# A change to a kernel

A Trainium2 kernel in Tile. Each change is traced through the code before it is run; then its result is given, and at the end why.

## The inputs

From the reference program:

~~~python
kernel_name = 'mk_xattn_ffn_d2_seqx_r8_b64c0d'
~~~

The reference program's inputs, by name, type and shape:

~~~text
x: float32 [16, 128, 256]
fside_S2_0: float32 [128]
ctx_2048: float32 [16, 128, 256]
L0_xattn_k: float32 [16, 256]
L0_ffn_W: float32 [256, 256]
L0_ffn_bias: float32 [256]
L0_ffn_rw1: float32 [64, 256]
L0_ffn_rb1: float32 [64]
L0_ffn_rw2: float32 [32, 64]
L0_ffn_rb2: float32 [32]
L0_ffn_A: float32 [16, 16, 256]
L0_ffn_B: float32 [16, 256, 16]
L0_ffn_gates: float32 [16]
L1_xattn_wq: float32 [256, 256]
L1_xattn_bq: float32 [256]
L1_xattn_wkv: float32 [512, 256]
L1_xattn_bkv: float32 [512]
L1_xattn_wp: float32 [256, 256]
L1_xattn_bp: float32 [256]
L1_ffn_router_w: float32 [32, 256]
L1_ffn_expert_bias: float32 [32]
L1_ffn_gate_w: float32 [32, 128, 256]
L1_ffn_up_w: float32 [32, 128, 256]
L1_ffn_down_w: float32 [32, 256, 128]
L1_ffn_shared_gate_w: float32 [128, 256]
L1_ffn_shared_up_w: float32 [128, 256]
L1_ffn_shared_down_w: float32 [256, 128]
~~~

## The kernel

This version passes the check below.

~~~python
from contextlib import ExitStack
import concourse.bass as bass
import concourse.tile as tile
from concourse import mybir
from concourse.masks import make_identity
from concourse._compat import with_exitstack
F32 = mybir.dt.float32
U32 = mybir.dt.uint32
I32 = mybir.dt.int32
ET = mybir.EngineType
AF = mybir.ActivationFunctionType
ALU = mybir.AluOpType
AX = mybir.AxisListType
P = 128
B = 16
S = 128
D = 256
NC2 = D // P
NH = 8
NF = S // NH
G = 4
NG = B // G
GT = G * S
E0, R0 = 16, 16
RH = 64
HEADS, DH = 16, 16
HW = 32
E1, TOPK, HID = 32, 4, 128
T = B * S
NDYN = T * TOPK // P - 1
NBLK = E1 + NDYN
RB = T // P
NRB = E1 * RB + 1
ZB = 4
XW = D + 2
NO_ROW = 2 * T * TOPK
EPS = 1e-5
ROUND = 12582912.0
RSQRT_BITS = float(0x5F3759DF)
@with_exitstack
def kernel_body(
    ctx: ExitStack,
    tc: tile.TileContext,
    x,
    ctxT,
    kpad,
    skip,
    rw1T,
    rb1,
    rw2T,
    rb2,
    gates,
    AT,
    WT,
    BT,
    bias0,
    wq,
    bq,
    wkvT,
    bk,
    bv,
    wp,
    bp,
    rwT,
    ebias,
    moe_w,
    out,
):
    nc = tc.nc
    V, A, PE, GP = nc.vector, nc.scalar, nc.tensor, nc.gpsimd
    keep = ctx.enter_context(tc.tile_pool(name="keep", bufs=1))
    psum = {}
    def open_psum(name, **banks):
        if psum:
            psum.pop("pool").__exit__(None, None, None)
        pool = tc.tile_pool(name=name, bufs=1, space=bass.MemoryType.PSUM, reuse_waits="tile")
        psum.update(pool=pool, tiles=pool.__enter__(), banks=banks)
    def bank(tag, name):
        return psum["tiles"].tile([P, 512], F32, tag=tag, name=name, bufs=psum["banks"][tag])
    def ps_a(name):
        return bank("a", name)
    def ps_b(name):
        return bank("b", name)
    def ps_c(name):
        return bank("c", name)
    open_psum("ps_conv", a=4, b=2, c=2)
    flip = [0]
    def evacuate(dst, src):
        flip[0] ^= 1
        if flip[0]:
            V.tensor_copy(dst, src)
        else:
            A.copy(dst, src)
    ident = keep.tile([P, P], F32, name="ident")
    make_identity(nc, ident)
    flipped = keep.tile([P, P], F32, name="flipped")
    GP.memset(flipped, 0.0)
    GP.affine_select(
        out=flipped, in_=flipped, compare_op=ALU.not_equal, fill=1.0,
        base=1 - P, pattern=[[1, P]], channel_multiplier=1,
    )
    minus_round = keep.tile([P, 1], F32, name="minus_round")
    GP.memset(minus_round, -ROUND)
    iota_u = keep.tile([P, E1], U32, name="iota_u")
    GP.iota(iota_u, pattern=[[1, E1]], base=0, channel_multiplier=0)
    iota_f = keep.tile([P, E1], F32, name="iota_f")
    V.tensor_copy(iota_f, iota_u)
    tri = keep.tile([P, P], F32, name="tri")
    GP.memset(tri, 1.0)
    GP.affine_select(
        out=tri, in_=tri, compare_op=ALU.is_gt, fill=0.0,
        base=0, pattern=[[1, P]], channel_multiplier=-1,
    )
    ones = keep.tile([P, P], F32, name="ones")
    GP.memset(ones, 1.0)
    upto = keep.tile([E1, 2, E1], F32, name="upto")
    GP.memset(upto, 1.0)
    GP.affine_select(
        out=upto[:, 0, :], in_=upto[:, 0, :], compare_op=ALU.is_ge, fill=0.0,
        base=0, pattern=[[1, E1]], channel_multiplier=-1,
    )
    V.tensor_copy(upto[:, 1, :], ident[:E1, :E1])
    row0 = keep.tile([P, E1], F32, name="row0")
    V.tensor_scalar(row0, iota_f, float(T), None, ALU.mult)
    full = keep.tile([P, RB - 1], F32, name="full")
    V.tensor_scalar(full, iota_f[:, 1:RB], float(P), None, ALU.mult)
    part_u = keep.tile([P, 1], U32, name="part_u")
    GP.iota(part_u, pattern=[[0, 1]], base=0, channel_multiplier=1)
    part_f = keep.tile([P, 1], F32, name="part_f")
    V.tensor_copy(part_f, part_u)
    def layernorm_stats(src, n, pool, name):
        mv = pool.tile([P, n, 2], F32, tag="ln_mv", name=f"mv_{name}")
        for j in range(n):
            st = pool.tile([P, 6], F32, tag="ln_st", name=f"st_{name}_{j}", bufs=4)
            V.bn_stats(st, src[:, j, :])
            V.bn_aggr(mv[:, j, :], st)
        hv = pool.tile([P, n], F32, tag="ln_hv", name=f"hv_{name}")
        V.tensor_scalar(hv, mv[:, :, 1], EPS, None, ALU.add)
        rs = pool.tile([P, n], F32, tag="ln_rs", name=f"rs_{name}")
        V.tensor_scalar(rs.bitcast(I32), hv.bitcast(I32), -0.5, RSQRT_BITS, ALU.mult, ALU.add)
        V.tensor_scalar(hv, hv, -0.5, None, ALU.mult)
        nb = pool.tile([P, n], F32, tag="ln_nb", name=f"nb_{name}")
        for _ in range(3):
            V.tensor_tensor(nb, rs, rs, ALU.mult)
            V.tensor_tensor(nb, nb, hv, ALU.mult)
            V.scalar_tensor_tensor(rs, nb, 1.5, rs, ALU.add, ALU.mult)
        V.scalar_tensor_tensor(nb, mv[:, :, 0], -1.0, rs, ALU.mult, ALU.mult)
        return rs, nb
    def normalize(dst, src, n, rs, nb):
        for j in range(n):
            A.activation(
                dst[:, j, :], src[:, j, :], AF.Identity, bias=nb[:, j : j + 1], scale=rs[:, j : j + 1]
            )
    def layernorm(dst, src, n, pool, name):
        rs, nb = layernorm_stats(src, n, pool, name)
        normalize(dst, src, n, rs, nb)
    def transpose_two(dst, src, j0, name, copy=None):
        pt = ps_b(f"pt_{name}_{j0}")
        ptv = pt.rearrange("p (j c s) -> p j c s", j=2, c=NC2)
        for j in range(2):
            for c in range(NC2):
                PE.transpose(ptv[:, j, c, :], src[:, j0 + j, c * P : (c + 1) * P], ident)
        (copy or evacuate)(dst[:, :, j0 : j0 + 2, :].rearrange("p c j s -> p j c s"), ptv)
    def transpose_pair(dst, src, name):
        for j0 in range(0, src.shape[1], 2):
            transpose_two(dst, src, j0, name)
    def quantize(dst, src, n, pool, name):
        am = pool.tile([P, n], F32, tag="q_am", name=f"am_{name}")
        V.tensor_reduce(am, src, AX.X, ALU.max, apply_absolute_value=True)
        sc = pool.tile([P, n], F32, tag="q_sc", name=f"sc_{name}")
        V.tensor_scalar(sc, am, 1.0 / 127.0, 1e-8, ALU.mult, ALU.max)
        rs = pool.tile([P, n], F32, tag="q_rs", name=f"rsc_{name}")
        V.reciprocal(rs, sc)
        for j in range(n):
            V.tensor_scalar(dst[:, j, :], src[:, j, :], rs[:, j : j + 1], ROUND, ALU.mult, ALU.add)
        return sc
    def unquantize(dst, n, sc):
        for j in range(n):
            V.tensor_scalar(
                dst[:, j, :], dst[:, j, :], ROUND, sc[:, j : j + 1], ALU.subtract, ALU.mult
            )
    xs_dram = tc.dram_tile([NRB * P, XW], F32, name="xs_dram")
    ys_dram = tc.dram_tile([T * TOPK, D], F32, name="ys_dram")
    x1 = [keep.tile([P, G, D], F32, name=f"x1_{g}") for g in range(NG)]
    rows_i = keep.tile([P, B, TOPK], I32, name="rows_i")
    hit = keep.tile([P, B, E1], F32, name="hit")
    before = keep.tile([P, B + 1, E1], F32, name="before")
    V.memset(before[:, 0, :], 0.0)
    result_u = keep.tile([P, B, TOPK], U32, name="result_u")
    GP.iota(result_u, pattern=[[P * TOPK, B], [1, TOPK]], base=0, channel_multiplier=TOPK)
    mid_pool = tc.tile_pool(name="mid", bufs=1)
    mid = mid_pool.__enter__()
    kTs = [mid.tile([P, NC2, 2, GT], F32, name=f"kT_{i}") for i in range(2)]
    vas = [mid.tile([P, G, HEADS, HW], F32, name=f"va_{i}") for i in range(2)]
    cT = mid.tile([P, NC2, B, S], F32, name="cT")
    cTf = cT.rearrange("p c b s -> p c (b s)")
    wkv_sb = mid.tile([P, NC2, 2 * D], F32, name="wkv_sb")
    bv_bc = mid.tile([P, D], F32, name="bv_bc")
    with tc.tile_pool(name="conv", bufs=1) as cp:
        xs = []
        for g in range(NG):
            t = cp.tile([P, G, D], F32, name=f"xs_{g}")
            nc.sync.dma_start(t, x[g * G : (g + 1) * G].rearrange("b s d -> s b d"))
            xs.append(t)
        HB = B // 2
        for hf in range(2):
            cols = slice(hf * HB * S, (hf + 1) * HB * S)
            A.dma_start(cTf[:, :, cols], ctxT[:, cols].rearrange("(c p) t -> p c t", p=P))
        tt = cp.tile([P, NF, D], F32, name="tt")
        row = kpad.shape[1]
        for f in range(0, NF, 2):
            tr = cp.tile([P, 2, D], F32, tag="tr", name=f"tr_{f}", bufs=3)
            nc.sync.dma_start(tr, bass.AP(kpad.tensor, f * row, [[1, P], [row, 2], [1, D]]))
            pt = ps_c(f"ptt_{f}")
            PE.matmul(pt, flipped, tr.rearrange("p f l -> p (f l)"), start=True, stop=True)
            evacuate(tt[:, f : f + 2, :].rearrange("p f l -> p (f l)"), pt)
        skip_bc = cp.tile([P, S], F32, name="skip_bc")
        A.dma_start(skip_bc, skip.partition_broadcast(P))
        def load(src, shape, name, pool=keep, eng=None):
            t = pool.tile(shape, F32, name=name)
            (eng or nc.sync).dma_start(t, src)
            return t
        chunked = "(c p) o -> p c o"
        nc.sync.dma_start(wkv_sb, wkvT.rearrange(chunked, p=P))
        bk_sb = load(bk, [P, NC2], "bk_sb")
        nc.sync.dma_start(bv_bc, bv.partition_broadcast(P))
        rw1_sb = load(rw1T.rearrange(chunked, p=P), [P, NC2, RH], "rw1_sb")
        rb1_sb = load(rb1, [RH, 1], "rb1_sb")
        rw2_sb = load(rw2T, [RH, E0], "rw2_sb")
        rb2_bc = load(rb2.partition_broadcast(P), [P, E0], "rb2_bc")
        gates_bc = load(gates.partition_broadcast(P), [P, E0], "gates_bc")
        at_sb = load(AT.rearrange(chunked, p=P), [P, NC2, E0 * R0], "at_sb")
        wt_sb = load(WT.rearrange(chunked, p=P), [P, NC2, D], "wt_sb")
        bt_sb = load(BT.rearrange(chunked, p=P), [P, NC2, D], "bt_sb")
        bias0_bc = load(bias0.partition_broadcast(P), [P, D], "bias0_bc")
        bq_sb = load(bq, [P, NC2], "bq_sb")
        bp_bc = load(bp.partition_broadcast(P), [P, D], "bp_bc")
        rw_sb = load(rwT.rearrange(chunked, p=P), [P, NC2, E1], "rw_sb")
        eb_bc = load(ebias.partition_broadcast(P), [P, E1], "eb_bc")
        rbg = keep.tile([P, E0], F32, name="rbg")
        GP.tensor_tensor(rbg, rb2_bc, gates_bc, ALU.add)
        odd = cp.tile([P, 1], U32, name="odd")
        V.tensor_scalar(odd, part_u, DH, None, ALU.bitwise_and)
        kq = keep.tile([P, 2], F32, name="kq")
        V.tensor_scalar(kq[:, 1:2], odd, 0.25 / DH, None, ALU.mult)
        V.tensor_scalar(kq[:, 0:1], kq[:, 1:2], -1.0, 0.25, ALU.mult, ALU.add)
        bkq = keep.tile([P, NC2, 2], F32, name="bkq")
        for i in range(2):
            V.tensor_scalar(bkq[:, :, i], bk_sb, kq[:, i : i + 1], None, ALU.mult)
        zero = cp.tile([P, 2 * XW], F32, name="zero")
        GP.memset(zero, 0.0)
        for e in range(E1):
            rows = xs_dram[e * T : e * T + ZB * P]
            nc.sync.dma_start(
                rows.rearrange("(m p n) d -> p m (n d)", p=P, n=2),
                zero.unsqueeze(1).to_broadcast([P, ZB // 2, 2 * XW]),
            )
        nc.sync.dma_start(xs_dram[E1 * T :], zero[:, :XW])
        vT = cp.tile([P, NC2, B, S], F32, name="vT")
        for g in range(NG):
            xn = cp.tile([P, G, D], F32, tag="xn1", name=f"xn1_{g}", bufs=2)
            layernorm(xn, xs[g], G, cp, f"a{g}")
            transpose_pair(vT[:, :, g * G : (g + 1) * G, :], xn, f"v{g}")
        oT = cp.tile([P, NC2, B, S], F32, name="oT")
        cube = [P, HB, NH, NH]
        for hf in range(2):
            bs = slice(hf * HB, (hf + 1) * HB)
            for f in range(NF):
                ch = slice(f * NH, (f + 1) * NH)
                kv = []
                for c in range(NC2):
                    t = cp.tile([P, 512], F32, tag=f"kv{c}", name=f"kv{c}_{hf}_{f}", bufs=3)
                    GP.tensor_tensor(
                        t.rearrange("p (b j i) -> p b j i", b=HB, j=NH),
                        vT[:, c, bs, ch].unsqueeze(2).to_broadcast(cube),
                        cT[:, c, bs, ch].unsqueeze(3).to_broadcast(cube),
                        ALU.mult,
                    )
                    kv.append(t)
                y = [ps_a(f"y{c}_{hf}_{f}") for c in range(NC2)]
                PE.matmul(y[0], tt[:, f, 0:P], kv[0], start=True, stop=True)
                PE.matmul(y[1], tt[:, f, P:D], kv[0], start=True, stop=False)
                PE.matmul(y[1], tt[:, f, 0:P], kv[1], start=False, stop=True)
                for c in range(NC2):
                    pr = cp.tile([P, 512], F32, tag="pr", name=f"pr{c}_{hf}_{f}", bufs=3)
                    prv = pr.rearrange("p (b j i) -> p b j i", b=HB, j=NH)
                    V.tensor_tensor(
                        prv,
                        y[c].rearrange("p (b j i) -> p b j i", b=HB, j=NH),
                        cT[:, c, bs, ch].unsqueeze(2).to_broadcast(cube),
                        ALU.mult,
                    )
                    V.tensor_reduce(oT[:, c, bs, ch], prv, AX.X, ALU.add)
            for c in range(NC2):
                flat = [P, HB, S]
                t1 = cp.tile(flat, F32, tag="sk1", name=f"sk1_{hf}_{c}", bufs=1)
                GP.tensor_tensor(t1, vT[:, c, bs, :], cT[:, c, bs, :], ALU.mult)
                GP.tensor_tensor(t1, t1, skip_bc.unsqueeze(1).to_broadcast(flat), ALU.mult)
                sk = cp.tile([P, HB * NF], F32, tag="sk", name=f"sk_{hf}_{c}", bufs=2)
                V.tensor_reduce(
                    sk, t1.rearrange("p b (f i) -> p (b f) i", i=NH), AX.X, ALU.add
                )
                t2 = cp.tile([P, HB * NF, NH], F32, tag="sk2", name=f"sk2_{hf}_{c}", bufs=1)
                GP.tensor_tensor(
                    t2,
                    cT[:, c, bs, :].rearrange("p b (f j) -> p (b f) j", j=NH),
                    sk.unsqueeze(2).to_broadcast([P, HB * NF, NH]),
                    ALU.mult,
                )
                ov = oT[:, c, bs, :].rearrange("p b (f j) -> p (b f) j", j=NH)
                GP.tensor_tensor(ov, ov, t2, ALU.add)
            for b0 in range(hf * HB, (hf + 1) * HB, 2):
                po = ps_b(f"po_{b0}")
                pov = po.rearrange("p (j c l) -> p j c l", j=2, c=NC2)
                for j in range(2):
                    for c in range(NC2):
                        PE.transpose(pov[:, j, c, :], oT[:, c, b0 + j, :], ident)
                g, j0 = divmod(b0, G)
                V.tensor_tensor(
                    x1[g][:, j0 : j0 + 2, :],
                    xs[g][:, j0 : j0 + 2, :],
                    po.rearrange("p (j d) -> p j d", j=2),
                    ALU.add,
                )
    sync_dep = mybir.DependencyInfo(mybir.DependencyClass.Sync, mybir.DependencyReason.DATA)
    scatters, results = [], []
    def apart(ins, group, done):
        tc.declare_no_dep(ins, group=group, reason="disjoint rows")
        tc.add_to_no_dep_group(group, ins)
        done.append(ins)
    def after(ins, done):
        for d in done:
            tc.add_manual_dep(ins, d.name, sync_dep, reason="rows of all")
    at_pool = tc.tile_pool(name="at", bufs=2, reuse_waits="tile")
    gw = at_pool.__enter__()
    rt_pool = tc.tile_pool(name="rt", bufs=2, side="right", reuse_waits="tile")
    rt = rt_pool.__enter__()
    for t in vas:
        GP.memset(t, 0.0)
        GP.memset(t[:, :, :, DH : DH + 1], 1.0)
    wsh = rt.tile([P, moe_w.shape[2]], F32, name="wsh", bufs=1)
    nc.sync.dma_start(wsh, moe_w[E1])
    acc = x1
    open_psum("ps_groups", s=3, b=2, v=1, c=2)
    def onehot(dst, idx, n, name):
        V.tensor_tensor(
            dst,
            iota_f[:, :n].unsqueeze(1).to_broadcast([P, G, n]),
            idx.unsqueeze(2).to_broadcast([P, G, n]),
            ALU.is_equal,
        )
    def top8(src, name, pool):
        n = src.shape[1]
        mx = pool.tile([P, n, 8], F32, tag="mx", name=f"mx_{name}")
        ix = pool.tile([P, n, 8], U32, tag="ix", name=f"ix_{name}")
        for j in range(n):
            V.max(mx[:, j, :], src[:, j, :])
            V.max_index(ix[:, j, :], mx[:, j, :], src[:, j, :])
        ixf = pool.tile([P, n, 8], F32, tag="ixf", name=f"ixf_{name}")
        V.tensor_copy(ixf, ix)
        return mx, ixf
    wdT = {nm: keep.tile([P, NC2, NC2, P], F32, name=f"{nm}_dT") for nm in ("wq", "wp")}
    wqdT, wpdT = [wdT[nm].rearrange("p c o s -> p c (o s)") for nm in ("wq", "wp")]
    def quantized_weights():
        for i, (nm, src) in enumerate((("wq", wq), ("wp", wp))):
            w = rt.tile([P, NC2, D], F32, tag=f"gu{i}", name=f"{nm}_sb", bufs=1)
            nc.sync.dma_start(w, src.rearrange("(c p) o -> p c o", p=P))
            wd = rt.tile([P, NC2, D], F32, tag="pick", name=f"{nm}_d", bufs=1)
            yield
            sc = quantize(wd, w, NC2, gw, nm)
            yield
            unquantize(wd, NC2, sc)
            yield
            yield
            transpose_pair(wdT[nm], wd, nm)
            yield
    def keys_values(t4):
        cols = slice(t4 * GT, (t4 + 1) * GT)
        for o in range(NC2):
            pk = ps_c(f"pk_{t4}_{o}")
            for c in range(NC2):
                PE.matmul(
                    pk, wkv_sb[:, c, o * P : (o + 1) * P], cTf[:, c, cols],
                    start=(c == 0), stop=(c == NC2 - 1),
                )
            V.tensor_scalar(
                kTs[t4 % 2][:, o, 0, :], pk, kq[:, 0:1], bkq[:, o, 0:1], ALU.mult, ALU.add
            )
            A.activation(
                kTs[t4 % 2][:, o, 1, :], pk, AF.Identity, bias=bkq[:, o, 1:2], scale=kq[:, 1:2]
            )
            yield
        for b in range(t4 * G, (t4 + 1) * G):
            pv = ps_c(f"pv_{b}")
            for c in range(NC2):
                PE.matmul(
                    pv[:, :D], cT[:, c, b, :], wkv_sb[:, c, D : 2 * D],
                    start=(c == 0), stop=(c == NC2 - 1),
                )
            V.tensor_tensor(
                vas[t4 % 2][:, b % G, :, 0:DH],
                pv[:, :D].rearrange("p (h d) -> p h d", d=DH),
                bv_bc.rearrange("p (h d) -> p h d", d=DH),
                ALU.add,
            )
            yield
    def prepare(g):
        xn = gw.tile([P, G, D], F32, tag="xn", name=f"xn2_{g}")
        rs, nb = layernorm_stats(x1[g], G, gw, f"b{g}")
        yield
        normalize(xn, x1[g], G, rs, nb)
        GP.tensor_tensor(x1[g], x1[g], bias0_bc.unsqueeze(1).to_broadcast([P, G, D]), ALU.add)
        yield
        xT = gw.tile([P, NC2, G, S], F32, tag="xT", name=f"xT2_{g}")
        yield
        for j0 in range(0, G, 2):
            transpose_two(xT, xn, j0, f"f{g}", A.copy)
            yield
        xTf = xT.rearrange("p c j s -> p c (j s)")
        ph = ps_c(f"ph_{g}")
        for c in range(NC2):
            PE.matmul(ph[:RH, :], rw1_sb[:, c, :], xTf[:, c, :], start=(c == 0), stop=(c == NC2 - 1))
        hT = gw.tile([RH, GT], F32, tag="hT", name=f"hT_{g}")
        A.activation(hT, ph[:RH, :], AF.Silu, bias=rb1_sb)
        yield
        yield
        pl = ps_c(f"pl_{g}")
        plv = pl[:, : G * E0].rearrange("p (j e) -> p j e", j=G)
        for j in range(G):
            PE.matmul(plv[:, j, :], hT[:, j * S : (j + 1) * S], rw2_sb, start=True, stop=True)
        small = [P, G, E0]
        lg = gw.tile(small, F32, tag="lg0", name=f"lg0_{g}")
        V.tensor_tensor(lg, plv, rbg.unsqueeze(1).to_broadcast(small), ALU.add)
        yield
        mx, ixf = top8(lg, f"r{g}", gw)
        yield
        df = gw.tile([P, G], F32, tag="df", name=f"df_{g}")
        V.tensor_tensor(df, mx[:, :, 1], mx[:, :, 0], ALU.subtract)
        e2 = gw.tile([P, G], F32, tag="e2", name=f"e2_{g}")
        A.activation(e2, df, AF.Exp)
        yield
        c1 = gw.tile([P, G], F32, tag="c1", name=f"c1_{g}")
        V.tensor_scalar(c1, e2, 1.0, None, ALU.add)
        V.reciprocal(c1, c1)
        c2 = gw.tile([P, G], F32, tag="c2", name=f"c2_{g}")
        V.tensor_tensor(c2, e2, c1, ALU.mult)
        co = gw.tile(small, F32, tag="co", name=f"co_{g}")
        oh = gw.tile(small, F32, tag="oh0", name=f"oh0_{g}")
        onehot(co, ixf[:, :, 0], E0, "co")
        V.tensor_tensor(co, co, c1.unsqueeze(2).to_broadcast(small), ALU.mult)
        onehot(oh, ixf[:, :, 1], E0, "oh")
        V.tensor_tensor(oh, oh, c2.unsqueeze(2).to_broadcast(small), ALU.mult)
        V.tensor_tensor(co, co, oh, ALU.add)
        wxs = {}
        for j0 in range(0, G, 2):
            pa = ps_c(f"pa_{g}_{j0}")
            pav = pa.rearrange("p (j e r) -> p j e r", j=2, e=E0)
            for j in range(2):
                for c in range(NC2):
                    PE.matmul(
                        pa[:, j * D : (j + 1) * D], xT[:, c, j0 + j, :], at_sb[:, c, :],
                        start=(c == 0), stop=(c == NC2 - 1),
                    )
            wx = gw.tile([P, 2, E0, R0], F32, tag="wx", name=f"wx_{g}_{j0}")
            V.tensor_tensor(
                wx, pav, co[:, j0 : j0 + 2, :].unsqueeze(3).to_broadcast([P, 2, E0, R0]), ALU.mult
            )
            wxs[j0] = wx
            yield
        yield
        for j0 in range(0, G, 2):
            wxT = gw.tile([P, NC2, 2, S], F32, tag="wxT", name=f"wxT_{g}_{j0}")
            transpose_two(wxT, wxs[j0].rearrange("p j e r -> p j (e r)"), 0, f"w{g}_{j0}", A.copy)
            yield
            pf = ps_c(f"pf_{g}_{j0}")
            for j in range(2):
                o = pf[:, j * D : (j + 1) * D]
                for c in range(NC2):
                    PE.matmul(o, xT[:, c, j0 + j, :], wt_sb[:, c, :], start=(c == 0), stop=False)
                for c in range(NC2):
                    PE.matmul(o, wxT[:, c, j, :], bt_sb[:, c, :], start=False, stop=(c == NC2 - 1))
            V.tensor_tensor(
                x1[g][:, j0 : j0 + 2, :], x1[g][:, j0 : j0 + 2, :],
                pf.rearrange("p (j d) -> p j d", j=2), ALU.add,
            )
            yield
        xn = gw.tile([P, G, D], F32, tag="xn", name=f"xn3_{g}")
        rs, nb = layernorm_stats(x1[g], G, gw, f"c{g}")
        yield
        normalize(xn, x1[g], G, rs, nb)
        GP.tensor_tensor(x1[g], x1[g], bp_bc.unsqueeze(1).to_broadcast([P, G, D]), ALU.add)
        yield
        yield
        sc = quantize(xn, xn, G, gw, f"x{g}")
        yield
        unquantize(xn, G, sc)
        yield
        yield
        xT = gw.tile([P, NC2, G, S], F32, tag="xT", name=f"xT3_{g}")
        for j0 in range(0, G, 2):
            transpose_two(xT, xn, j0, f"q{g}", A.copy)
            yield
        yield
        qT = gw.tile([P, NC2, GT], F32, tag="qT", name=f"qT_{g}", bufs=3)
        for o in range(NC2):
            pq = ps_c(f"pq_{g}_{o}")
            for c in range(NC2):
                PE.matmul(
                    pq, wqdT[:, c, o * P : (o + 1) * P], xT[:, c].rearrange("p j s -> p (j s)"),
                    start=(c == 0), stop=(c == NC2 - 1),
                )
            A.activation(qT[:, o, :], pq, AF.Identity, bias=bq_sb[:, o : o + 1])
        ready[g] = qT
        yield
    ready = {}
    def attention():
        n_steps = 4 * B
        exs, pts, eTs, pvs, ods, scs = {}, {}, {}, {}, {}, {}
        ss = {}
        for n in range(n_steps + 8):
            if n < n_steps:
                b, r = divmod(n, 4)
                g, j = divmod(b, G)
                if r % 2 == 0:
                    seq = slice(j * S, (j + 1) * S)
                    for i in range(2):
                        ss[n + i] = bank("s", f"s_{n + i}")
                    for c in range(NC2):
                        for i in range(2):
                            rows = slice((r + i) * HW, (r + i + 1) * HW)
                            PE.matmul(
                                ss[n + i][:, c * 2 * S : (c + 1) * 2 * S].rearrange("p (h m) -> p h m", h=2),
                                ready[g][rows, c, seq], kTs[g % 2][rows, c, :, seq],
                                start=True, stop=True, tile_position=((r + i) * HW, 0),
                            )
                sc = ss.pop(n)
                scv = sc.rearrange("p (a m) -> p a m", a=4)
                nm = gw.tile([P, 4], F32, tag="nm", name=f"nm_{n}", bufs=4)
                V.tensor_reduce(nm, scv, AX.X, ALU.max)
                ex = gw.tile([P, 4, S], F32, tag="ex", name=f"ex_{n}", bufs=4)
                V.tensor_tensor(
                    ex, scv, nm.unsqueeze(2).to_broadcast([P, 4, S]), ALU.subtract
                )
                A.activation(ex, ex, AF.Exp)
                exs[n] = ex
            m = n - 2
            if 0 <= m < n_steps:
                ex = exs.pop(m)
                pt = ps_b(f"pe_{m}")
                for a in range(4):
                    PE.transpose(pt[:, a * S : (a + 1) * S], ex[:, a, :], ident)
                eT = gw.tile([P, 4, S], F32, tag="eT", name=f"eT_{m}", bufs=3)
                A.copy(eT.rearrange("p a n -> p (a n)"), pt)
                eTs[m] = eT
            m = n - 3
            if 0 <= m < n_steps:
                b, r = divmod(m, 4)
                if r == 0:
                    pvs[b] = bank("v", f"pav_{b}")
                eT = eTs.pop(m)
                g, j = divmod(b, G)
                for a in range(4):
                    PE.matmul(
                        pvs[b][a * HW : (a + 1) * HW, r * S : (r + 1) * S],
                        vas[g % 2][:, j, a // 2 * NH + r * 2 + a % 2, :], eT[:, a, :], start=True, stop=True,
                        tile_position=(0, a * HW),
                    )
                if r == 3:
                    oh = gw.tile([P, 4, S], F32, tag="oh", name=f"oh_{b}", bufs=1)
                    A.copy(oh.rearrange("p r n -> p (r n)"), pvs.pop(b))
                    ods[b] = oh
            m = n - 4
            if 0 <= m < n_steps and m % 4 == 3:
                b = m // 4
                oh = ods.pop(b)
                po = ps_c(f"po_{b}")
                for r in range(4):
                    PE.transpose(po[:, r * S : (r + 1) * S], oh[:, r, :], ident)
                pov = po.rearrange("p (h d) -> p h d", d=HW)
                rd = gw.tile([P, HEADS], F32, tag="rd", name=f"rd_{b}")
                V.reciprocal(rd, pov[:, :, DH])
                ob = gw.tile([P, 1, D], F32, tag="ob", name=f"ob_{b}")
                V.tensor_tensor(
                    ob.rearrange("p one (h d) -> p (one h) d", d=DH), pov[:, :, 0:DH],
                    rd.unsqueeze(2).to_broadcast([P, HEADS, DH]), ALU.mult,
                )
                ods[b] = gw.tile([P, 1, D], F32, tag="od", name=f"od_{b}")
                scs[b] = quantize(ods[b], ob, 1, gw, f"o{b}")
            m = n - 6
            if 0 <= m < n_steps and m % 4 == 3:
                b = m // 4
                od = ods.pop(b)
                pt = ps_b(f"pot_{b}")
                for c in range(NC2):
                    PE.transpose(pt[:, c * P : (c + 1) * P], od[:, 0, c * P : (c + 1) * P], ident)
                oTb = gw.tile([P, NC2, S], F32, tag="oTb", name=f"oTb_{b}")
                A.activation(
                    oTb.rearrange("p c n -> p (c n)"), pt[:, :D], AF.Identity, bias=minus_round
                )
                ods[b] = oTb
            m = n - 7
            if 0 <= m < n_steps and m % 4 == 3:
                b = m // 4
                g, j = divmod(b, G)
                oTb = ods.pop(b)
                pp = ps_c(f"pp_{b}")
                for c in range(NC2):
                    PE.matmul(
                        pp[:, :D], oTb[:, c, :], wpdT[:, c, :], start=(c == 0), stop=(c == NC2 - 1)
                    )
                V.scalar_tensor_tensor(
                    acc[g][:, j, :], pp[:, :D], scs.pop(b), acc[g][:, j, :], ALU.mult, ALU.add
                )
            yield
    xT4s = {}
    def route(b0, n):
        g, j0 = divmod(b0, G)
        src = acc[g][:, j0 : j0 + n, :]
        m = 2 if b0 == B - 4 else G
        xe = rt.tile([P, m, TOPK, XW], F32, tag=f"xe{m}", name=f"xe_{b0}", bufs=1)[:, :n]
        rs, nb = layernorm_stats(src, n, rt, f"d{b0}")
        yield
        normalize(xe[:, :, 0, :D], src, n, rs, nb)
        yield
        for j in range(n):
            A.copy(xe[:, j, 1:, :D], xe[:, j, 0:1, :D].to_broadcast([P, TOPK - 1, D]))
        GP.tensor_copy(xe[:, :, :, D].bitcast(U32), result_u[:, b0 : b0 + n, :])
        yield
        if j0 == 0:
            xT4s[g] = rt.tile([P, NC2, G, S], F32, tag="xT4", name=f"xT4_{g}")
        xT4 = xT4s[g][:, :, j0 : j0 + n, :]
        for j in range(0, n, 2):
            transpose_two(xT4, xe[:, :, 0, :D], j, f"m{b0}", A.copy)
            yield
        yield
        pl = ps_c(f"pr_{b0}")
        plv = pl[:, : n * E1].rearrange("p (j e) -> p j e", j=n)
        for j in range(n):
            for c in range(NC2):
                PE.matmul(
                    plv[:, j, :], xT4[:, c, j, :], rw_sb[:, c, :],
                    start=(c == 0), stop=(c == NC2 - 1),
                )
        shape = [P, n, E1]
        def tmp(name):
            return rt.tile(shape, F32, tag=name, name=f"{name}_{b0}", bufs=1)
        z = tmp("z")
        yield
        V.tensor_copy(z, plv)
        yield
        e = tmp("e")
        A.activation(e, z, AF.Abs)
        A.activation(e, e, AF.Exp, scale=-1.0)
        yield
        u = tmp("u")
        V.tensor_scalar(u, e, 1.0, None, ALU.add)
        yield
        ln = tmp("ln")
        A.activation(ln, u, AF.Ln)
        V.tensor_scalar(u, u, 1.0, None, ALU.subtract)
        one = tmp("one")
        V.tensor_scalar(one, u, 0.0, None, ALU.is_equal)
        V.tensor_tensor(u, u, one, ALU.add)
        V.reciprocal(u, u)
        yield
        V.tensor_tensor(ln, ln, u, ALU.mult)
        V.tensor_tensor(ln, ln, one, ALU.add)
        V.tensor_tensor(ln, ln, e, ALU.mult)
        V.scalar_tensor_tensor(z, z, 0.0, ln, ALU.max, ALU.add)
        sco = tmp("sco")
        yield
        A.activation(sco, z, AF.Sqrt)
        yield
        bsc = tmp("bsc")
        V.tensor_tensor(bsc, sco, eb_bc.unsqueeze(1).to_broadcast(shape), ALU.add)
        _, ixf = top8(bsc, f"m{b0}", rt)
        yield
        four = [P, n, TOPK, E1]
        oh = rt.tile(four, F32, tag="oh4", name=f"oh4_{b0}", bufs=1)
        V.tensor_tensor(
            oh, iota_f.unsqueeze(1).unsqueeze(1).to_broadcast(four),
            ixf[:, :, :TOPK].unsqueeze(3).to_broadcast(four), ALU.is_equal,
        )
        tiles = slice(b0, b0 + n)
        V.tensor_reduce(hit[:, tiles, :], oh.rearrange("p j k e -> p j e k"), AX.X, ALU.add)
        for j in range(b0, b0 + n):
            V.tensor_tensor(before[:, j + 1, :], before[:, j, :], hit[:, j, :], ALU.add)
        yield
        pr = ps_c(f"prank_{b0}")
        prv = pr[:, : n * E1]
        PE.matmul(prv, tri, hit[:, tiles, :].rearrange("p j e -> p (j e)"), start=True, stop=False)
        PE.matmul(prv, ones, before[:, tiles, :].rearrange("p j e -> p (j e)"), start=False, stop=True)
        pick = rt.tile(four, F32, tag="pick", name=f"pick_{b0}", bufs=1)
        V.tensor_tensor(pick, oh, sco.unsqueeze(2).to_broadcast(four), ALU.mult)
        share = rt.tile([P, n, TOPK], F32, tag="share", name=f"share_{b0}")
        V.tensor_reduce(share, pick, AX.X, ALU.add)
        sm = rt.tile([P, n], F32, tag="sm", name=f"sm_{b0}")
        V.tensor_reduce(sm, share, AX.X, ALU.add)
        V.tensor_scalar(sm, sm, 1e-20, None, ALU.add)
        V.reciprocal(sm, sm)
        V.tensor_tensor(
            xe[:, :, :, D + 1], share, sm.unsqueeze(2).to_broadcast([P, n, TOPK]), ALU.mult
        )
        row = tmp("row")
        V.tensor_tensor(
            row, prv.rearrange("p (j e) -> p j e", j=n),
            row0.unsqueeze(1).to_broadcast(shape), ALU.add,
        )
        V.tensor_tensor(pick, oh, row.unsqueeze(2).to_broadcast(four), ALU.mult)
        rows_f = rt.tile([P, n, TOPK], F32, tag="rows_f", name=f"rows_f_{b0}")
        V.tensor_reduce(rows_f, pick, AX.X, ALU.add)
        V.tensor_copy(rows_i[:, tiles, :], rows_f)
        for j in range(n):
            for k in range(TOPK):
                d = GP.indirect_dma_start(
                    out=xs_dram, in_=xe[:, j, k, :], in_offset=None,
                    out_offset=bass.IndirectOffsetOnAxis(ap=rows_i[:, b0 + j, k : k + 1], axis=0),
                )
                apart(d.ins, "scatter", scatters)
        yield
    up0 = NC2 * 2 * HID
    def shared_expert(g):
        xT4 = xT4s.pop(g)
        wgu = wsh[:, :up0].rearrange("p (c w i) -> p c w i", c=NC2, w=2)
        xTf = xT4.rearrange("p c j s -> p c (j s)")
        gu = []
        for w in range(2):
            pgu = ps_c(f"pg{w}_{g}")
            for c in range(NC2):
                PE.matmul(pgu, wgu[:, c, w, :], xTf[:, c, :], start=(c == 0), stop=(c == NC2 - 1))
            t = rt.tile([P, GT], F32, tag=f"gu{w}", name=f"gus{w}_{g}", bufs=1)
            V.tensor_scalar(t, pgu, 7.0, -7.0, ALU.min, ALU.max)
            gu.append(t)
            yield
        gc, uc = gu
        A.activation(gc, gc, AF.Silu)
        V.tensor_tensor(uc, gc, uc, ALU.mult)
        yield
        for j0 in range(0, G, 2):
            pd = ps_c(f"pd_{g}_{j0}")
            for j in range(2):
                PE.matmul(
                    pd[:, j * D : (j + 1) * D],
                    uc[:, (j0 + j) * S : (j0 + j + 1) * S], wsh[:, up0 : up0 + D],
                    start=True, stop=True,
                )
            V.tensor_tensor(
                acc[g][:, j0 : j0 + 2, :], acc[g][:, j0 : j0 + 2, :],
                pd.rearrange("p (j d) -> p j d", j=2), ALU.add,
            )
            yield
    left = keep.tile([P, NBLK], F32, name="left")
    table = keep.tile([1, 2, P], I32, name="table")
    none = keep.tile([P, NBLK], I32, name="none")
    bits = keep.tile([P, NBLK], I32, name="bits")
    def block_table():
        pn = ps_c("pn")
        PE.matmul(pn[:E1, 0:1], before[:, B, :], ones[:, 0:1], start=True, stop=True)
        n = rt.tile([E1, 1], F32, name="n_e", bufs=1)
        yield
        V.tensor_copy(n, pn[:E1, 0:1])
        own = rt.tile([E1, E1], F32, name="own", bufs=1)
        V.tensor_scalar(own, ident[:E1, :E1], n, None, ALU.mult)
        pw = bank("v", "pw")
        PE.matmul(pw[:, :E1], ones[:E1, :], own, start=True, stop=True)
        yield
        V.tensor_copy(left[:, :E1], pw[:, :E1])
        over = rt.tile([E1, RB - 1], F32, name="over", bufs=1)
        V.tensor_scalar(over, full[:E1, :], n, None, ALU.is_lt)
        more = rt.tile([E1, 1], F32, name="more", bufs=1)
        V.tensor_reduce(more, over, AX.X, ALU.add)
        more_bc = rt.tile([E1, P], F32, name="more_bc", bufs=1)
        V.tensor_copy(more_bc, more.to_broadcast([E1, P]))
        pc = ps_c("pc")
        PE.matmul(pc[:, : 2 * E1], more_bc, upto.rearrange("p a e -> p (a e)"), start=True, stop=True)
        yield
        cm = rt.tile([P, 2, E1], F32, name="cm", bufs=1)
        V.tensor_copy(cm.rearrange("p a e -> p (a e)"), pc[:, : 2 * E1])
        past = rt.tile([P, E1], F32, name="past", bufs=1)
        V.tensor_scalar(past, cm[:, 0, :], part_f, None, ALU.is_le)
        er = rt.tile([P, 2], F32, name="er", bufs=1)
        V.tensor_reduce(er[:, 0:1], past, AX.X, ALU.add)
        V.tensor_tensor(past, past, cm[:, 1, :], ALU.mult)
        off = rt.tile([P, 1], F32, name="off", bufs=1)
        V.tensor_reduce(off, past, AX.X, ALU.add)
        V.scalar_tensor_tensor(off, off, -1.0, part_f, ALU.mult, ALU.add)
        V.tensor_scalar(off, off, 1.0, None, ALU.add)
        V.scalar_tensor_tensor(er[:, 1:2], er[:, 0:1], float(RB), off, ALU.mult, ALU.add)
        V.tensor_scalar(er[:, 1:2], er[:, 1:2], float(E1 * RB), None, ALU.min)
        of = rt.tile([P, E1], F32, name="of", bufs=1)
        V.tensor_scalar(of, iota_f, er[:, 0:1], None, ALU.is_equal)
        V.tensor_tensor(of, of, left[:, :E1], ALU.mult)
        rest = rt.tile([P, 1], F32, name="rest", bufs=1)
        V.tensor_reduce(rest, of, AX.X, ALU.add)
        V.scalar_tensor_tensor(rest, off, -float(P), rest, ALU.mult, ALU.add)
        more_own = rt.tile([NDYN, NDYN], F32, name="more_own", bufs=1)
        V.tensor_scalar(more_own, ident[:NDYN, :NDYN], rest[:NDYN, :], None, ALU.mult)
        PE.matmul(pw[:, E1:NBLK], ones[:NDYN, :], more_own, start=True, stop=True)
        yield
        V.tensor_copy(left[:, E1:NBLK], pw[:, E1:NBLK])
        V.tensor_scalar(er[:, 0:1], er[:, 0:1], float(E1 - 1), None, ALU.min)
        pe = ps_c("per")
        for i in range(2):
            PE.matmul(pe[0:1, i * P : (i + 1) * P], er[:, i : i + 1], ident, start=True, stop=True)
        yield
        V.tensor_copy(table.rearrange("p a q -> p (a q)"), pe[0:1, : 2 * P])
        free = rt.tile([P, NBLK], F32, name="free", bufs=1)
        V.tensor_scalar(free, left, part_f, None, ALU.is_le)
        V.tensor_scalar(none, free, float(NO_ROW), None, ALU.mult)
        V.tensor_scalar(bits, free, 1.0, None, ALU.subtract)
        yield
    xs_blocks = xs_dram.rearrange("(n p) d -> n p d", p=P)
    def load_rows(b, rb):
        xb = yp.tile([P, XW], F32, tag="xb", name=f"xb_{b}", bufs=14)
        ld = nc.sync.dma_start(xb, xs_blocks[rb].rearrange("n p d -> (n p) d"))
        after(ld.ins, scatters)
        return xb
    def turn(b, xb):
        pt = ps_b(f"xbt_{b}")
        for c in range(NC2):
            PE.transpose(pt[:, c * P : (c + 1) * P], xb[:, c * P : (c + 1) * P], ident)
        xbT = yp.tile([P, NC2, P], F32, tag="xbT", name=f"xbT_{b}", bufs=4)
        evacuate(xbT.rearrange("p c n -> p (c n)"), pt[:, :D])
        return xbT
    def hidden(b, xbT, w):
        pgu = ps_a(f"pgu_{b}")
        if b < E1:
            for i in range(2):
                for c in range(NC2):
                    PE.matmul(
                        pgu[:, i * P : (i + 1) * P], w((c * 2 + i) * HID, HID), xbT[:, c, :],
                        start=(c == 0), stop=(c == NC2 - 1),
                    )
        else:
            for c in range(NC2):
                PE.matmul(
                    pgu[:, : 2 * P], xbT[:, c, :], w(c * 2 * HID, 2 * HID),
                    start=(c == 0), stop=(c == NC2 - 1),
                )
        gu = yp.tile([P, 2, P], F32, tag="gu", name=f"gu_{b}", bufs=3)
        V.tensor_scalar(
            gu.rearrange("p w n -> p (w n)"), pgu[:, : 2 * P], 7.0, -7.0, ALU.min, ALU.max
        )
        A.activation(gu[:, 0, :], gu[:, 0, :], AF.Silu)
        hb = yp.tile([P, P], F32, tag="hb", name=f"hb_{b}", bufs=5)
        V.tensor_tensor(hb, gu[:, 0, :], gu[:, 1, :], ALU.mult)
        return hb
    def turn_hidden(b, hr):
        pt = ps_b(f"hbt_{b}")
        PE.transpose(pt[:, :P], hr, ident)
        hb = yp.tile([P, P], F32, tag="hbT", name=f"hbT_{b}", bufs=3)
        evacuate(hb, pt[:, :P])
        return hb
    def down(b, xb, hb, w):
        pd = ps_c(f"pdb_{b}")
        PE.matmul(pd[:, :D], hb, w(up0, D), start=True, stop=True)
        yb = yp.tile([P, D], F32, tag="yb", name=f"yb_{b}", bufs=16)
        A.activation(yb, pd[:, :D], AF.Copy, scale=xb[:, D + 1 : D + 2])
        ri = yp.tile([P, 1], I32, tag="ri", name=f"ri_{b}", bufs=16)
        V.tensor_scalar(
            ri, xb[:, D : D + 1].bitcast(I32), bits[:, b : b + 1], none[:, b : b + 1],
            ALU.bitwise_and, ALU.bitwise_or,
        )
        d = GP.indirect_dma_start(
            out=ys_dram, in_=yb, in_offset=None,
            out_offset=bass.IndirectOffsetOnAxis(ap=ri, axis=0),
            bounds_check=T * TOPK - 1, oob_is_err=False,
        )
        apart(d.ins, "results", results)
    def combine(g):
        for j in range(g * G, (g + 1) * G):
            yg = yp.tile([P, TOPK * D], F32, tag="yg", name=f"yg_{j}", bufs=6)
            eng = nc.sync if j % 2 else nc.scalar
            ld = eng.dma_start(
                yg, ys_dram[j * P * TOPK : (j + 1) * P * TOPK].rearrange("(p k) d -> p (k d)", p=P)
            )
            after(ld.ins, results)
            E = GP if j % 3 == 2 else V
            E.tensor_tensor(yg[:, : 2 * D], yg[:, : 2 * D], yg[:, 2 * D :], ALU.add)
            E.tensor_tensor(yg[:, :D], yg[:, :D], yg[:, D : 2 * D], ALU.add)
            E.tensor_tensor(acc[g][:, j % G, :], acc[g][:, j % G, :], yg[:, :D], ALU.add)
            if j % 2:
                nc.sync.dma_start(
                    out[j - 1 : j + 1].rearrange("b s d -> s b d"), acc[g][:, j % G - 1 : j % G + 1, :]
                )
    def chain(*stages):
        for stage in stages:
            yield from stage
    def turns(*stages):
        stages = list(stages)
        while stages:
            stages = [st for st in stages if next(st, stages) is not stages]
    def later(stage, n):
        for _ in range(n):
            yield
        yield from stage
    turns(prepare(0), later(prepare(1), 4), later(keys_values(0), 8), later(quantized_weights(), 8))
    attend = attention()
    behind = ahead = iter(())
    for g in range(NG):
        ahead = chain(
            ahead,
            keys_values(g + 1) if g + 1 < NG else (),
            prepare(g + 2) if g + 2 < NG else (),
        )
        for r in range(16):
            next(attend)
            if g and r == 7:
                behind = chain(behind, route((g - 1) * G, G), *([shared_expert(g - 1)] if g - 1 < 2 else []))
            for _ in range(2 if g + 1 < NG else 4):
                next(ahead, None)
                next(behind, None)
    turns(ahead)
    behind = chain(behind, route(B - 4, 2))
    turns(attend, behind, behind, behind)
    at_pool.__exit__(None, None, None)
    mid_pool.__exit__(None, None, None)
    wt_pool = ctx.enter_context(tc.tile_pool(name="wt", bufs=1, reuse_waits="tile"))
    wts = wt_pool.tile([P, E1, moe_w.shape[2]], F32, name="wts")
    EARLY = 12
    for e in range(EARLY):
        nc.sync.dma_start(wts[:, e, :], moe_w[e])
    turns(route(B - 2, 2))
    turns(block_table(), chain(shared_expert(NG - 2), shared_expert(NG - 1)))
    rt_pool.__exit__(None, None, None)
    open_psum("ps_blocks", a=4, b=2, c=2)
    yp = ctx.enter_context(tc.tile_pool(name="yp", bufs=1, reuse_waits="tile"))
    def own_weights(e):
        return lambda at, n: wts[:, e, at : at + n]
    def further_weights(q):
        e = nc.values_load(
            table[0:1, 0, q : q + 1], engines=[ET.PE], min_val=0, max_val=E1 - 1,
            skip_runtime_bounds_check_because="a count of experts",
        )
        return lambda at, n: wts[:, bass.ds(e, 1), at : at + n].rearrange("p o n -> p (o n)")
    def row_block(q):
        rb = nc.values_load(
            table[0:1, 1, q : q + 1], engines=[ET.SP], min_val=0, max_val=NRB - 1,
            skip_runtime_bounds_check_because="a block of the table",
        )
        return bass.ds(rb, 1)
    LEAD, TURN, LAG = 8, 2, 3
    xbs, xbTs, hbs, ws = {}, {}, {}, {}
    for i in range(-LEAD, NBLK + LAG):
        if 0 <= i < E1 - EARLY:
            A.dma_start(wts[:, EARLY + i, :], moe_w[EARLY + i])
        b = i + LEAD
        if b < NBLK:
            xbs[b] = load_rows(b, slice(b * RB, b * RB + 1) if b < E1 else row_block(b - E1))
        b = i + TURN
        if 0 <= b < NBLK:
            xbTs[b] = turn(b, xbs[b])
        if 0 <= i < NBLK:
            ws[i] = own_weights(i) if i < E1 else further_weights(i - E1)
            hbs[i] = hidden(i, xbTs.pop(i), ws[i])
        b = i - LAG + 1
        if E1 <= b < NBLK:
            hbs[b] = turn_hidden(b, hbs[b])
        b = i - LAG
        if 0 <= b < NBLK:
            down(b, xbs.pop(b), hbs.pop(b), ws.pop(b))
    for g in range(NG):
        combine(g)
    psum.pop("pool").__exit__(None, None, None)
def _inputs(i):
    import numpy as np
    def a(name):
        return np.asarray(i[name])
    k = a("L0_xattn_k")
    kpad = np.zeros((NF, P - 1 + D), k.dtype)
    kpad[:, P - 1 :] = k
    gu = np.stack([a("L1_ffn_gate_w"), a("L1_ffn_up_w")], 1)
    gus = np.stack([a("L1_ffn_shared_gate_w"), a("L1_ffn_shared_up_w")], 0)[None]
    gu = np.concatenate([gu, gus], 0)
    gu = gu.reshape(E1 + 1, 2, HID, NC2, P).transpose(0, 4, 3, 1, 2).reshape(E1 + 1, P, -1)
    dn = np.concatenate([a("L1_ffn_down_w"), a("L1_ffn_shared_down_w")[None]], 0)
    moe_w = np.concatenate([gu, dn.transpose(0, 2, 1)], 2)
    wkv, bkv = a("L1_xattn_wkv"), a("L1_xattn_bkv")
    def columns(v):
        return v.reshape(NC2, P).T
    return {
        "x": a("x"),
        "ctxT": a("ctx_2048").transpose(2, 0, 1).reshape(D, B * S),
        "kpad": kpad,
        "skip": a("fside_S2_0").reshape(1, S),
        "rw1T": a("L0_ffn_rw1").T,
        "rb1": a("L0_ffn_rb1").reshape(RH, 1),
        "rw2T": a("L0_ffn_rw2")[:E0].T,
        "rb2": a("L0_ffn_rb2")[:E0].reshape(1, E0),
        "gates": a("L0_ffn_gates").reshape(1, E0),
        "AT": a("L0_ffn_A").reshape(E0 * R0, D).T,
        "WT": a("L0_ffn_W").T,
        "BT": a("L0_ffn_B").transpose(0, 2, 1).reshape(E0 * R0, D),
        "bias0": a("L0_ffn_bias").reshape(1, D),
        "wq": a("L1_xattn_wq"),
        "bq": columns(a("L1_xattn_bq")),
        "wkvT": wkv.T,
        "bk": columns(bkv[:D]),
        "bv": bkv[D:].reshape(1, D),
        "wp": a("L1_xattn_wp").reshape(D, NC2, 4, 2, DH).transpose(0, 2, 1, 3, 4).reshape(D, D),
        "bp": a("L1_xattn_bp").reshape(1, D),
        "rwT": a("L1_ffn_router_w").T,
        "ebias": a("L1_ffn_expert_bias").reshape(1, E1),
        "moe_w": moe_w,
    }
def kernel(**inputs):
    import numpy as _np
    import concourse.bacc as _bacc
    import concourse.tile as _tile
    from concourse import mybir as _mybir
    from concourse.bass_utils import run_bass_kernel_spmd as _run
    nc = _bacc.Bacc("TRN2", target_bir_lowering=False, num_devices=1)
    arrays, args = {}, []
    for name, v in _inputs(inputs).items():
        v = _np.ascontiguousarray(v)
        arrays[f"in_{name}_dram"] = v
        args.append(
            nc.dram_tensor(f"in_{name}_dram", v.shape, _mybir.dt.from_np(v.dtype), kind="ExternalInput").ap()
        )
    args.append(nc.dram_tensor("out_0_dram", (B, S, D), F32, kind="ExternalOutput").ap())
    with _tile.TileContext(nc) as tc:
        kernel_body(tc, *args)
    r = _run(nc, [arrays], core_ids=[0])
    return r.results[0]["out_0_dram"]
~~~

## The check

Each version is built for the chip and then run in the instruction-level simulator with its race detector on. The run must end, and the outputs must be finite and agree with the reference within bounds. A version can fail by a data race, a semaphore race, a deadlock, NaN or inf, wrong values, a read of memory that it has not written, or a refusal by the build. The simulator fills memory that was never written with NaN and refuses most reads of bytes that still belong to an earlier tile. Tile gives a tile its slot at its first write; tiles of one tag take their slots in the order in which the code first writes them, while other ready work may be reordered; a deadlock over slots is found when the kernel is built.

## Change 1, to the kernel above

~~~diff
--- before.py
+++ after.py
@@ -1,4 +1,4 @@
-from contextlib import ExitStack
+from contextlib import ExitStack, nullcontext
 import concourse.bass as bass
 import concourse.tile as tile
 from concourse import mybir
@@ -536,7 +536,9 @@
                 sc = ss.pop(n)
                 scv = sc.rearrange("p (a m) -> p a m", a=4)
                 nm = gw.tile([P, 4], F32, tag="nm", name=f"nm_{n}", bufs=4)
-                V.tensor_reduce(nm, scv, AX.X, ALU.max)
+                mx = V.tensor_reduce(nm, scv, AX.X, ALU.max)
+                for _ in range(1 if n < n_steps - 16 else 2):
+                    waiting and scatter()
                 ex = gw.tile([P, 4, S], F32, tag="ex", name=f"ex_{n}", bufs=4)
                 V.tensor_tensor(
                     ex, scv, nm.unsqueeze(2).to_broadcast([P, 4, S]), ALU.subtract
@@ -613,6 +615,18 @@
                 )
             yield
     xT4s = {}
+    waiting = []
+    def scatter():
+        xe, b, j, k = waiting.pop(0)
+        d = GP.indirect_dma_start(
+            out=xs_dram, in_=xe[:, j, k, :], in_offset=None,
+            out_offset=bass.IndirectOffsetOnAxis(ap=rows_i[:, b, k : k + 1], axis=0),
+        )
+        apart(d.ins, "scatter", scatters)
+        return d.ins
+    def pace(ins):
+        if waiting:
+            tc.add_manual_dep(scatter(), ins.name, sync_dep, reason="one by one")
     def route(b0, n):
         g, j0 = divmod(b0, G)
         src = acc[g][:, j0 : j0 + n, :]
@@ -710,13 +724,10 @@
         rows_f = rt.tile([P, n, TOPK], F32, tag="rows_f", name=f"rows_f_{b0}")
         V.tensor_reduce(rows_f, pick, AX.X, ALU.add)
         V.tensor_copy(rows_i[:, tiles, :], rows_f)
-        for j in range(n):
-            for k in range(TOPK):
-                d = GP.indirect_dma_start(
-                    out=xs_dram, in_=xe[:, j, k, :], in_offset=None,
-                    out_offset=bass.IndirectOffsetOnAxis(ap=rows_i[:, b0 + j, k : k + 1], axis=0),
-                )
-                apart(d.ins, "scatter", scatters)
+        waiting.extend((xe, b0 + j, j, k) for j in range(n) for k in range(TOPK))
+        if g + 1 == NG:
+            while waiting:
+                scatter()
         yield
     up0 = NC2 * 2 * HID
     def shared_expert(g):
@@ -896,6 +907,7 @@
         yield from stage
     turns(prepare(0), later(prepare(1), 4), later(keys_values(0), 8), later(quantized_weights(), 8))
     attend = attention()
+    HURRY = 400
     behind = ahead = iter(())
     for g in range(NG):
         ahead = chain(
@@ -904,7 +916,8 @@
             prepare(g + 2) if g + 2 < NG else (),
         )
         for r in range(16):
-            next(attend)
+            with tc.high_priority(HURRY) if g + 1 == NG else nullcontext():
+                next(attend)
             if g and r == 7:
                 behind = chain(behind, route((g - 1) * G, G), *([shared_expert(g - 1)] if g - 1 < 2 else []))
             for _ in range(2 if g + 1 < NG else 4):
@@ -912,7 +925,13 @@
                 next(behind, None)
     turns(ahead)
     behind = chain(behind, route(B - 4, 2))
-    turns(attend, behind, behind, behind)
+    def hurried():
+        while True:
+            with tc.high_priority(HURRY):
+                if next(attend, turns) is turns:
+                    return
+            yield
+    turns(hurried(), behind, behind, behind)
     at_pool.__exit__(None, None, None)
     mid_pool.__exit__(None, None, None)
     wt_pool = ctx.enter_context(tc.tile_pool(name="wt", bufs=1, reuse_waits="tile"))
@@ -943,7 +962,7 @@
     xbs, xbTs, hbs, ws = {}, {}, {}, {}
     for i in range(-LEAD, NBLK + LAG):
         if 0 <= i < E1 - EARLY:
-            A.dma_start(wts[:, EARLY + i, :], moe_w[EARLY + i])
+            tc.keep_in_program_order(A.dma_start(wts[:, EARLY + i, :], moe_w[EARLY + i]))
         b = i + LEAD
         if b < NBLK:
             xbs[b] = load_rows(b, slice(b * RB, b * RB + 1) if b < E1 else row_block(b - E1))
~~~

### Trace

**Step 1. The hunks.**
- H1: imports `nullcontext`.
- H2: names the reduce `mx`; each attention step n < 64 traces one `scatter()` (two for n ≥ 48) if `waiting` is non-empty. Touches `xe`, `rows_i`, `xs_dram`, list `scatters`.
- H3: defines `waiting`, `scatter`, `pace` (never called).
- H4: `route` queues its n·4 scatters; it flushes at once only when `g + 1 == NG`. Tags `xe4` (bufs=1) and `xe2` (bufs=1).
- H5: `HURRY = 400`.
- H6: attention steps of g = 3 are traced under `tc.high_priority`.
- H7: the tail of `attend` runs through `hurried()`.
- H8: wraps the `wts` DMA in `tc.keep_in_program_order`.

**Step 2. Length of a route in `next` calls.** For n = 4 the yields are: stats (1), normalize (2), copies (3), two transposes (4, 5), blank (6), after `z` (7), copy (8), Exp (9), `u` (10), reciprocal (11), `sco` (12), Sqrt (13), top8 (14), `before` (15), final (16). `waiting.extend` runs in call 16. The first write of `xe` is `normalize`, in call 2. `shared_expert` yields 2 + 1 + 2 = 5 times. The generators are lazy, but `g, j0 = divmod(b0, G)` makes `g` the route's own group.

**Step 3. When the queue fills and drains.** Main loop step n = 16g + r; `next(attend)` comes before the `behind` calls.
- g = 1: `route(0, 4)` is chained at r = 7, two calls per r, so call 16 falls at r = 14 (n = 30). 16 entries wait. Pops at n = 31, 32, …, 46, one each, since n < 48.
- g = 2: `route(4, 4)` is chained at r = 7 (n = 39). `shared_expert(0)` ended at r = 1. Calls 1 and 2 both run at n = 39, so `xe_4` is allocated and written by `normalize` there. At that point 9 scatters of `xe_0` are traced (n = 31..39) and 7 are not.
- `route(4, 4)` queues 16 at n = 46, when the queue has just emptied. Pops: n = 47 one, n = 48..54 two each (15 in all), n = 55 the last one.
- g = 3: `route(8, 4)` is chained at r = 7 (n = 55), after the pop at n = 55, so all `xe_4` scatters precede `xe_8`. With four calls per r, call 16 falls at r = 10 (n = 58). Its g is 2, so no flush. Pops at n = 59..63: 10 entries; 6 remain, because n ≥ 64 skips the `if n < n_steps` block.
- `route(12, 2)` has g = 3 and flushes those 6 plus its own 8. It uses tag `xe2`. `route(14, 2)` uses `xe4` again, traced after `turns(...)` has flushed everything.

All 64 scatters are traced before the first `load_rows`, so `after(ld.ins, scatters)` still names each of them. No scatter is lost.

**Step 4. The overlap of `xe_0` and `xe_4`.** Both are `rt.tile(..., tag=f"xe{m}", bufs=1)` with m = 4: one slot. Seven readers of `xe_0` (n = 40..46) are traced after the first write of `xe_4` (n = 39). The tile is released after all its accessors, and the slot is given at first write, so `normalize(xe_4)` on ScalarE must wait for all 16 scatters of `xe_0`. No stale read follows; the question is whether the late scatters depend on anything behind that write.

Data inputs of the late scatters: `xe_0`, `rows_i[:, b, k]` for b ≤ 3 (written at n = 30 by `V.tensor_copy(rows_i[:, tiles, :], rows_f)`), and the zero fill of `xs_dram`. All were traced before n = 39. `rows_i[:, 4:8]` is written at n = 46 after the pop, a disjoint range. `pace` would have tied a scatter to `mx`, but it is not called, so no scatter has an edge to an attention instruction.

**Step 5. Queue neighbours on GpSimd.** After n = 39 the code traces `GP.tensor_copy(xe[:, :, :, D]...)` of `xe_4` (call 3, n = 40, after that step's pop), with six `xe_0` scatters traced after it. In strict trace order on that queue this would be a cycle: the copy needs the slot, and the slot needs those six. The check states that first writes within one tag keep code order while other ready work may be reordered. The copy is not ready until the slot is free, and the scatters are ready since n = 30, so they go ahead of it. The scatters write `xs_dram`, not a tile of tag `xe4`, so the first-write order of that tag does not bind them. `GP.tensor_tensor(x1[g], ...)` in `prepare(3)` is traced during g = 1; even if it stands earlier in the queue it does not depend on `xe_4`.

**Step 6. Pool option `reuse_waits="tile"`.** `rt` is opened with it. What it does when a tile is still accessed after the next tile of its tag is written is not printed. `ods[b]` is allocated and written in the same step, which does not bear on this. The stated rule (slot at first write, deadlock only on a cycle) is what is applied; step 5 found no cycle under it.

**Step 7. Order among the scatters and the zero fill.** `apart` removes dependences only inside group "scatter", for "disjoint rows". The rows come from `row0 + rank`, unchanged by the diff. The zero DMAs into `xs_dram` were traced in the conv phase and remain tracked predecessors. The tuple is `(xe, b0 + j, j, k)` and is unpacked as `xe, b, j, k`, giving `xe[:, j, k, :]` and `rows_i[:, b, k:k+1]`: the same operands as before. For b0 = 8, j = 3, k = 3: `rows_i[:, 11, 3:4]`, in range.

**Step 8. Writers of `xe` before the reads.** Columns `:D` come from normalize and `A.copy`, column D from `GP.tensor_copy`, column D+1 from `V.tensor_tensor`; all precede `waiting.extend`. Deferring the read only moves it later. `rt_pool` closes after `block_table`, later than the last scatter.

**Step 9. `hurried()` and priorities.** `attend` has 72 steps; 64 ran, 8 remain. `next(attend, turns) is turns` ends the generator on exhaustion; the `yield` is outside the `with`, so `behind` is not traced under the priority. Priority alters the order of ready work, not dependences. Tags used by both hurried and unhurried work are PSUM `b`, `c` (2 banks each), first written in code order. A hurried `ps_c` tile waits for earlier ones such as `pr_8`, which need `xe_8`, which needs the `xe_4` scatters, all traced by n = 55 and independent of later attention steps. Row-tile score matmuls still go to separate `s` banks, `ss[n]` and `ss[n + 1]`.

**Step 10. `keep_in_program_order`.** It receives the handle returned by `dma_start`, while the other `tc` calls take `.ins`. Its signature and that of `high_priority` are not printed. If it pins the DMA on the ScalarE queue: the DMA for expert 12 + i is traced at step i, writes a range of `wts` no one read before, and is first read by `hidden(12 + i)` twelve steps later. For its data it needs only the `wts` space, and the pin would tie it to work traced before it, so likely no cycle arises.

**Step 11. Weighing.** No new space, no changed operand, no missing scatter. The riskiest new access is the read of `xe_0` by seven scatters traced after `normalize(xe[:, :, 0, :D], ...)` of `xe_4` in a single slot. It closes because `scatter()` has no input later than `V.tensor_copy(rows_i[:, tiles, :], rows_f)` of its own route and `pace` is unused. The residual risks, in order: a slot deadlock at build if the scheduler does not lift those scatters, then a refusal over the argument in H8. The forecast is a pass.

Verdict before the run: it passes the check (chance of passing: 62 in 100).

### Result

The version passed the check.

## Why change 1 passed

A near version deadlocked:

~~~text
DeadlockException: Deadlock detected!
Tile xe_4_3142 (needed by I-3205, InstTensorCopy from kernel.py::641) is waiting for a slot of tag 'xe4' of pool 'rt' (bufs=1); all of that tag's slots are held by xe_0_2382.
Tile ex_43_3290 (needed by I-3291, InstTensorTensor from kernel.py::543) is waiting for a slot of tag 'ex' of pool 'at' (bufs=4); all of that tag's slots are held by ex_39_3110, ex_40_3187, ex_41_3218, ex_42_3254.
Tile s_46_3403 (needed by I-3405, InstMatmult from kernel.py::531) is waiting for a slot of tag 's' of pool 'ps_groups' (bufs=3); all of that tag's slots are held by s_43_3244, s_44_3327, s_45_3328.
[cut]
~~~

From that version to this one:

~~~diff
--- before.py
+++ after.py
@@ -539,5 +539,5 @@
                 mx = V.tensor_reduce(nm, scv, AX.X, ALU.max)
                 for _ in range(1 if n < n_steps - 16 else 2):
-                    pace(mx.ins)
+                    waiting and scatter()
                 ex = gw.tile([P, 4, S], F32, tag="ex", name=f"ex_{n}", bufs=4)
                 V.tensor_tensor(
@@ -908,5 +908,5 @@
     turns(prepare(0), later(prepare(1), 4), later(keys_values(0), 8), later(quantized_weights(), 8))
     attend = attention()
-    HURRY = 0
+    HURRY = 400
     behind = ahead = iter(())
     for g in range(NG):
~~~

The weak place is tag `xe4` (`bufs=1`). Scatters of `xe_0` are popped at n = 31..46, while `xe_4` is written from n = 39, so seven come late. The deciding rule comes from the check and the message, not a skill page: a slot stays held until the tile's last reader is done, and tiles of one tag are first written in code order. `waiting and scatter()` gives those readers no input later than n = 30, so they run early and free the slot.

`pace(mx.ins)` makes each scatter wait for its step's reduce (argument order as in `after`). In the message `xe_4` waits on `xe_0`; I-3205 is likely `GP.tensor_copy(xe[:, :, :, D]...)`. The message is cut, so the next link is likely: `transpose_two(xT4, ...)` reads `xe_4` and writes tag `b` at n = 40, before `pe_39` at n = 41. So `ex_39` stays held, `ex_43` waits, `s_43` stays held and `s_46` waits. The reduce of step 46 never runs, and the sixteenth `xe_0` scatter waits for it. The other line that differs, `HURRY`, is applied only to attention steps from n = 48 on, later than every step named here, so it is not what removes this cycle.

The version was not run on a chip.

The trace in hindsight. Step 9 is false where it names only PSUM `b` and `c` as tags used by both hurried and unhurried work. The attention steps n < 48 are unhurried and write `s`, `v`, `ex` and attention's other tags too, and `quantize` in `prepare` shares `q_am`, `q_sc` and `q_rs`. The code-order rule covers those tags as well, so the forecast stands. Step 4 decided it: seven readers of `xe_0` (n = 40..46) follow the write of `xe_4`, and "`pace` ... is not called". The counts of step 3 hold: 16 + 16 + 16 + 8 + 8 = 64 scatters, 6 left after n = 63. Step 5 rested on the stated reordering rule, step 6 on the unprinted meaning of `reuse_waits="tile"`, step 10 on unprinted signatures. The pass settles both doubts of step 11: the scheduler lifts the late scatters, and `keep_in_program_order` accepts the DMA handle. The trace did not follow the chain through tags `b`, `ex` and `s` that makes `pace` fatal.

To carry over. When readers of a `bufs=1` tile are deferred past the first write of the next tile of its tag, list everything those readers wait for, manual edges included. Follow each through the other tags' slots to see whether it leads back to the new tile.
